# A change to a kernel

A Trainium2 kernel in raw Bass. Each change is traced through the code before it is run; then its result is given, and at the end why.

## The kernel

This version passes the check below. Parts that the changes do not touch are left out, as marked.

~~~python
from contextlib import ExitStack
import concourse.bass as bass
from concourse import mybir
F32 = mybir.dt.float32
U8 = mybir.dt.uint8
ALU = mybir.AluOpType
ACT = mybir.ActivationFunctionType
AX_X = mybir.AxisListType.X
P = 128
NBATCH, SEQ, DM = 8, 256, 256
TILES = NBATCH * SEQ // P
EPS = 1e-5
DIN, NSTATE, TAPS, RANK = 512, 16, 4, 64
CH = DIN // P
HALVES = 2
HB = NBATCH // HALVES
HT = HB * SEQ
HTILES = HT // P
# ... lines 19 to 43 left out
def mamba_block(nc, dram, x_sb, ident, shared, load_next):
    with ExitStack() as ctx:
        def sb(name, shape, dt=F32):
            return ctx.enter_context(nc.sbuf_tensor(name, shape, dt))
        def sem(name):
            return ctx.enter_context(nc.semaphore(name))
        own = carve(shared, MAMBA_SHARED)
        in_w = own["in_w"]
        xp_w = own["xp_w"]
        dt_w = own["dt_w"]
        out_w = sb("out_w", [P, CH, DM])
        cols = sb("cols", [P, 2, NCOLS])
        a_neg = sb("a_neg", [P, 2, CH * NSTATE])
# ... lines 57 to 69 stand in the diff
        gate = sb("gate", [P, CH, HT])
        xc_fwd = sb("xc_fwd", [P, CH, HT])
        xc_tail = own["xc_tail"]
        xc = [[xc_fwd[:, c, :] for c in range(CH)],
              [xc_tail[:, 0, :], xc_tail[:, 1, :], norm_t[:, 0, :], norm_t[:, 1, :]]]
        delta = work
        gated = work
        du = sb("du", [P, CH, HT])
        xdbl = own["xdbl"]
        bc = sb("bc", [P, 2, 2, HT])
        decay = sb("decay", [P, 2, HT])
        inject = sb("inject", [P, 2, HT])
        state = sb("state", [P, 2, HT])
        readout = sb("readout", [P, 2, HT])
        inject_of = [inject[:, 0, :], inject[:, 1, :], xc_fwd[:, 0, :], xc_fwd[:, 1, :]]
        h_of = [state[:, 0, :], state[:, 1, :], xc_fwd[:, 2, :], xc_fwd[:, 3, :]]
        soft_ln = [inject[:, 0, :], inject[:, 1, :], state[:, 0, :], state[:, 1, :]]
# ... lines 87 to 98 stand in the diff
        banks = psum[:, :, :].rearrange("p c n -> p (c n)")
        block = ctx.enter_context(nc.Block())
        def direction(hf, d):
            return hf * 2 + d
        Y_ADDS = NSTATE * CH + 2
        STRIPS = 4
        SCANS = STRIPS + NSTATE * CH
        def by_batch(ap):
            return ap.rearrange("p (b l) -> p b l", b=HB)
        @block.sync
        def _(sp):
            x_tiles = dram["x"].rearrange("(t p) d -> p t d", p=P)
            sp.dma_start(cols[:, :, :], dram["mamba_cols"]).then_inc(s["cols_loaded"], 16)
# ... lines 112 to 118 stand in the diff
            sp.dma_start(out_w[:, :, :], dram["out_w"].rearrange("(c p) n -> p c n", p=P)).then_inc(s["w_loaded"], 16)
            def load_row(kind, slot, d, n):
                rows = bc_dram[d].rearrange("(k n) t -> n k t", k=2)[:, kind:kind + 1, :]
                src = (rows[n:n + 1] if isinstance(n, int) else rows[bass.ds(n, 1)]).partition_broadcast(P)
                sp.dma_start(bc[:, slot, kind:kind + 1, :], src.rearrange("p a k t -> p (a k) t")).then_inc(bc_loaded[kind][slot], 16)
            with sp.Fori(0, HALVES) as hf:
                for d in range(2):
                    sp.wait_ge(s["xdbl_ready"], direction(hf, d) * 2 + 2)
                    sp.dma_start(bc_dram[d], xdbl[RANK:XD, d, :]).then_inc(s["bc_stored"], 16)
                    sp.wait_ge(s["bc_stored"], direction(hf, d) * 16 + 16)
                    for k in range(2):
                        if d:
                            sp.wait_ge(s["inject_ready"], direction(hf, d) * (NSTATE * CH) - (1 - k) * CH)
                        load_row(0, k, d, k)
                    for k in range(2):
                        if d:
                            sp.wait_ge(s["readout_ready"], direction(hf, d) * (NSTATE * CH) - (1 - k) * CH)
                        load_row(1, k, d, k)
                    with sp.Fori(0, NSTATE // 2 - 1) as j:
                        for k in range(2):
                            used = direction(hf, d) * (NSTATE * CH) + j * (2 * CH) + (k + 1) * CH
                            sp.wait_ge(s["inject_ready"], used)
                            load_row(0, k, d, j * 2 + (2 + k))
                            sp.wait_ge(s["readout_ready"], used)
                            load_row(1, k, d, j * 2 + (2 + k))
            sp.wait_ge(s["readout_ready"], HALVES * 2 * NSTATE * CH - 2 * CH)
            load_next(sp)
        @block.gpsimd
        def _(pool):
            pool.memset(pow_c[:, 0, :], EPS).then_inc(s["consts_set"], 1)
# ... lines 149 to 160 stand in the diff
                        pool.wait_ge(s["sp_corr"], dirs * CH + c + 1)
                        pool.tensor_tensor(delta[:, c, :], delta[:, c, :], soft_w[c], ALU.subtract).then_inc(s["sp_diff_pool"], 1)
                    pool.wait_ge(s["delta_ready"], dirs * CH + 1)
                    pool.wait_ge(s["y_added"], dirs * Y_ADDS + 1)
                    pool.tensor_tensor(du[:, 0, :], delta[:, 0, :], xc[d][0], ALU.mult).then_inc(s["du_pool"], 1)
                    with pool.Fori(0, NSTATE // 2) as j:
                        for k in range(2):
                            pool.wait_ge(bc_loaded[0][k], dirs * (8 * NSTATE) + j * 16 + 16)
                            for c in range(CH):
                                if k == 0:
                                    if c == 0:
                                        pool.wait_ge(s["du_pool"], dirs + 1)
                                    else:
                                        pool.wait_ge(s["du_dve"], dirs * (CH - 1) + c)
# ... lines 175 to 180 stand in the diff
            act.activation(a_exp[:, :, :], cols[:, :, C_ALOG:NCOLS], ACT.Exp).then_inc(s["a_exped"], 1)
            with act.Fori(0, HALVES) as hf:
                def conv_first(d, c):
                    at = PAD * 2 if d else 0
                    act.activation(by_batch(xc[d][c]), xpad[:, c, :, at:at + SEQ],
                                   ACT.Identity, bias=cols[:, d, C_CONVB + c:C_CONVB + c + 1],
                                   scale=cols[:, d, C_CONVW + TAPS * c:C_CONVW + TAPS * c + 1]).then_inc(s["conv_first"], 1)
                def conv_silu(d, c):
                    act.wait_ge(s["conv_sum_ready"], direction(hf, d) * CH + c + 1)
                    act.activation(xc[d][c], xc[d][c], ACT.Silu).then_inc(s["xc_ready"], 1)
                def gate_silu(c):
                    act.wait_ge(s["inproj_ready"], hf * (2 * CH) + CH + c + 1)
                    act.activation(gate[:, c, :], sums[c], ACT.Silu).then_inc(s["gate_read"], 1)
                def save_xdbl(d):
                    for b in range(2):
                        act.wait_ge(s["xproj_ready"], direction(hf, d) * 2 + b + 1)
                        src = sums[CH - 1 if d else 0][0:XD, b * BANK:(b + 1) * BANK]
                        act.activation(xdbl[0:XD, d, b * BANK:(b + 1) * BANK], src, ACT.Copy).then_inc(s["xdbl_ready"], 1)
                act.wait_ge(s["tr_ready"], hf * 2 + 2)
                act.activation(norm_t[:, 1, :], sums[1], ACT.Copy).then_inc(s["norm_t_ready"], 1)
                act.wait_ge(s["pads_zero"], 2)
                for c in range(CH):
                    act.wait_ge(s["inproj_ready"], hf * (2 * CH) + c + 1)
                    act.activation(xpad_mid[:, c, :, :], by_batch(sums[c]), ACT.Copy).then_inc(s["xpad_read"], 1)
# ... lines 205 to 222 left out
                for d in range(2):
                    dirs = direction(hf, d)
                    if d:
                        for c in range(0, CH, 2):
                            act.wait_ge(s["y_added"], dirs * Y_ADDS - (CH - 1 - c))
                            act.activation(xpad_mid[:, c, :, :], by_batch(sums[c]), ACT.Copy).then_inc(s["y_saved_act"], 1)
                    def relu_abs(c):
                        act.wait_ge(s["dtproj_ready"], dirs * CH + c + 1)
                        bias = cols[:, d, C_DTB + c:C_DTB + c + 1]
                        act.activation(delta[:, c, :], sums[c], ACT.Relu, bias=bias).then_inc(s["sp_relu"], 1)
                        if d:
                            act.wait_ge(s["readout_ready"], dirs * (NSTATE * CH))
                        act.activation(soft_ln[c], sums[c], ACT.Abs, bias=bias).then_inc(s["sp_abs"], 1)
                    def exponential(c):
                        act.wait_ge(s["sp_abs"], dirs * CH + c + 1)
                        act.activation(du[:, c, :], soft_ln[c], ACT.Exp, scale=-1.0).then_inc(s["sp_exp"], 1)
# ... lines 239 to 246 left out
                    for c in range(CH):
                        act.wait_ge(s["sp_exp"], dirs * CH + c + 1)
                        act.activation(soft_ln[c], du[:, c, :], ACT.Ln, bias=1.0).then_inc(s["sp_ln"], 1)
                    if d == 0:
                        save_xdbl(1)
                    act.wait_ge(s["a_ready"], 1)
                    lo, hi = (1, SEQ) if d == 0 else (0, SEQ - 1)
                    with act.Fori(0, NSTATE // 2) as j:
                        for k in range(2):
                            for c in range(CH):
                                step = k * CH + c
                                if k == 0:
                                    act.wait_ge(s["delta_ready"], dirs * CH + c + 1)
# ... lines 260 to 265 stand in the diff
            with pe.Fori(0, HALVES) as hf:
                def x_proj(d):
                    for b in range(2):
                        for c in range(CH):
                            last = pe.matmul(sums[CH - 1 if d else 0][0:XD, b * BANK:(b + 1) * BANK], xp_w[:, d, c, :],
                                             xc[d][c][:, b * BANK:(b + 1) * BANK], start=c == 0, stop=c == CH - 1)
                        last.then_inc(s["xproj_ready"], 1)
                for c in range(2):
                    for t in range(HTILES):
                        pe.wait_ge(s["norm_ready"], hf * HTILES + t + 1)
                        last = pe.transpose(sums[c][:, t * P:(t + 1) * P], normed[:, t, c * P:(c + 1) * P], ident[:, :])
                    last.then_inc(s["tr_ready"], 1)
                pe.wait_ge(s["in_w_loaded"], 16)
                pe.wait_ge(s["norm_t_ready"], hf * 2 + 2)
                for m in range(2 * CH):
                    if m >= CH:
                        pe.wait_ge(s["xpad_read"], hf * CH + m - CH + 1)
                    for b in range(2):
                        for c in range(2):
                            last = pe.matmul(sums[m % CH][:, b * BANK:(b + 1) * BANK], in_w[:, c, m * P:(m + 1) * P],
                                             norm_t[:, c, b * BANK:(b + 1) * BANK], start=c == 0, stop=c == 1)
                    last.then_inc(s["inproj_ready"], 1)
                pe.wait_ge(s["xdbl_zero"], 1)
                pe.wait_ge(s["xc_ready"], direction(hf, 0) * CH + CH)
                pe.wait_ge(s["gate_read"], hf * CH + 1)
                pe.wait_ge(s["w_loaded"], 48)
                x_proj(0)
                for d in range(2):
                    dirs = direction(hf, d)
                    for c in range(CH):
# ... lines 296 to 302 left out
                        for b in range(2):
                            last = pe.matmul(sums[c][:, b * BANK:(b + 1) * BANK], dt_w[:, d, c * P:(c + 1) * P],
                                             xdbl[:, d, b * BANK:(b + 1) * BANK], start=True, stop=True)
                        last.then_inc(s["dtproj_ready"], 1)
                    pe.wait_ge(s["diag_ready"], 2 * CH)
                    for c in range(CH):
# ... lines 309 to 314 left out
                        for b in range(2):
                            cut = slice(b * BANK, (b + 1) * BANK)
                            last = pe.matmul(sums[c][:, cut], d_diag[:, d, c, :], xc[d][c][:, cut],
                                             start=True, stop=False, skip_group_check=True)
                            if d:
                                y_fwd = xpad_mid[:, c, b * HB // 2:(b + 1) * HB // 2, :]
                                last = pe.matmul(sums[c][:, cut], ident[:, :], y_fwd, start=False, stop=False, skip_group_check=True)
                        if c >= 2:
                            last.then_inc(s["y_added"], 1)
                    with pe.Fori(0, NSTATE // 2) as j:
                        for k in range(2):
                            for c in range(CH):
                                pe.wait_ge(s["readout_ready"], dirs * (NSTATE * CH) + j * (2 * CH) + k * CH + c + 1)
                                for b in range(2):
# ... lines 329 to 342 stand in the diff
            dve.wait_ge(s["cols_loaded"], 16)
            dve.wait_ge(s["ident_loaded"], 16)
            dve.wait_ge(s["a_exped"], 1)
            dve.tensor_scalar(a_neg[:, :, :], a_exp[:, :, :], -1.0, None, ALU.mult).then_inc(s["a_ready"], 1)
            for d in range(2):
# ... lines 348 to 365 stand in the diff
                    dirs = direction(hf, d)
                    for c in range(CH):
                        dve.wait_ge(s["conv_first"], dirs * CH + c + 1)
                        acc = by_batch(xc[d][c])
                        for k in range(1, TAPS):
                            at = PAD * 2 - k if d else k
                            if k > 1:
                                dve.wait_ge(s["conv_step"], dirs * (CH * 2) + c * 2 + k - 1)
                            w = cols[:, d, C_CONVW + TAPS * c + k:C_CONVW + TAPS * c + k + 1]
                            step = dve.scalar_tensor_tensor(out=acc, in0=xpad[:, c, :, at:at + SEQ], scalar=w, in1=acc,
                                                            op0=ALU.mult, op1=ALU.add)
                            step.then_inc(s["conv_sum_ready"] if k == TAPS - 1 else s["conv_step"], 1)
                for d in range(2):
                    dirs = direction(hf, d)
                    if d:
                        for c in range(1, CH, 2):
                            dve.wait_ge(s["y_added"], dirs * Y_ADDS - (CH - 1 - c))
                            dve.tensor_copy(xpad_mid[:, c, :, :], by_batch(sums[c])).then_inc(s["y_saved_dve"], 1)
                    for c in range(CH):
                        dve.wait_ge(s["sp_exp"], dirs * CH + c + 1)
                        dve.tensor_scalar(soft_w[c], du[:, c, :], 1.0, None, ALU.add).then_inc(s["sp_w"], 1)
                        dve.wait_ge(s["sp_w"], dirs * CH + c + 1)
                        dve.scalar_tensor_tensor(out=soft_w[c], in0=soft_w[c], scalar=1.0,
                                                 in1=du[:, c, :], op0=ALU.subtract, op1=ALU.subtract).then_inc(s["sp_corr"], 1)
                        if c % 2:
                            dve.wait_ge(s["sp_corr"], dirs * CH + c + 1)
                            dve.tensor_tensor(delta[:, c, :], delta[:, c, :], soft_w[c], ALU.subtract).then_inc(s["sp_diff_dve"], 1)
# ... lines 393 to 398 left out
                    for c in range(CH):
                        dve.wait_ge(s["sp_diff_dve" if c % 2 else "sp_diff_pool"], dirs * (CH // 2) + c // 2 + 1)
                        dve.wait_ge(s["sp_ln"], dirs * CH + c + 1)
                        dve.tensor_tensor(delta[:, c, :], delta[:, c, :], soft_ln[c], ALU.add).then_inc(s["delta_ready"], 1)
                        if c:
                            dve.wait_ge(s["delta_ready"], dirs * CH + c + 1)
                            dve.tensor_tensor(du[:, c, :], delta[:, c, :], xc[d][c], ALU.mult).then_inc(s["du_dve"], 1)
                    with dve.Fori(0, NSTATE // 2) as j:
                        def scan(step):
# ... lines 408 to 411 left out
                            way = slice(None, None, -1) if d else slice(None)
                            dve.tensor_tensor_scan(h[:, way], decay[:, slot, :][:, way], inject_of[step % CH][:, way],
                                                   0.0, ALU.mult, ALU.add).then_inc(s["strip_and_scan"], 1)
                        def read_out(step):
# ... lines 416 to 419 left out
                            dve.tensor_tensor(readout[:, step % 2, :], h_of[step % CH], bc[:, step // CH, 1, :],
                                              ALU.mult).then_inc(s["readout_ready"], 1)
                        scan(0)
                        for step in range(1, 2 * CH):
                            scan(step)
                            read_out(step - 1)
                        read_out(2 * CH - 1)
                for c in range(CH):
# ... lines 428 to 439 stand in the diff
DC = 192
CK = (P, DC - P)
E0 = 256
NH, DK, LAT, ROPE = 8, 128, 32, 32
KEYW = LAT + ROPE + 1
H4, DH = 4, 64
FF, LR = 1024, 64
FLT_MAX = 3.4028234663852886e38
# ... lines 448 to 469 left out
PER = {
# ... lines 471 to 473 left out
    "stats": 20, "moments": 20, "var": 5, "rstd": 5, "normed": 20, "turned": 10, "turned_act": 5, "turned_dve": 5,
# ... lines 475 to 490 left out
def load_layers(sp, dram, shared, mask_u8, s_in, s_ctx):
    w = carve(shared, WEIGHTS)
    def load(dst, src):
        sp.dma_start(dst, src).then_inc(s_in, 16)
# ... lines 495 to 497 left out
    sp.dma_start(w["ctx"][:, :, :], ctx_rows[:, 0:PT_, :]).then_inc(s_ctx, 16)
# ... lines 499 to 521 left out
def layers_block(nc, dram, x_sb, ident, shared, mask_u8, s_in, s_ctx):
    with ExitStack() as ctx:
        def sb(name, shape, dt=F32):
            return ctx.enter_context(nc.sbuf_tensor(name, shape, dt))
# ... lines 526 to 534 left out
        wq0, wk0, wv0, wo0, wf, w_dq, w_kv, uq_t, uk_t, uv_t, w_o, fold_q = (
            w[n] for n in "wq0 wk0 wv0 wo0 wf w_dq w_kv uq_t uk_t uv_t w_o fold_q".split())
        wq1, wkv1, wlkv1, wo1, u1, v1w, u2, v2w, cols, rows, ctx_sb = (
            w[n] for n in "wq1 wkv1 wlkv1 wo1 u1 v1w u2 v2w cols rows ctx".split())
# ... lines 539 to 565 left out
        stats = sb("lstats", [P, 2, PT_, 6])
# ... lines 567 to 569 left out
        prider = sb("prider", [P, 1])
        half_c = sb("half_c", [P, 4 * PT_])
        rstd = sb("lrstd", [P, 2, PT_])
# ... lines 573 to 611 left out
        def _(sp):
            ctx_rows = dram["ctx"].rearrange("(t p) d -> p t d", p=P)
            out_rows = dram["out"].rearrange("(t p) d -> p t d", p=P)
            def store(it):
                sp.wait_ge(s["x_added"], it * PER["x_added"] + PER["x_added"])
                sp.dma_start(out_rows[:, bass.ds(it * PT_, PT_), :], x_sb[:, bass.ds(it * PT_, PT_), :]).then_inc(s_out, 16)
            with sp.Fori(0, PAIRS - 1) as it:
                sp.wait_ge(s["c_normed"], it * PER["c_normed"] + PT_)
                sp.dma_start(ctx_sb[:, :, :], ctx_rows[:, bass.ds(it * PT_ + PT_, PT_), :]).then_inc(s["c_loaded"], 16)
                store(it)
            store(PAIRS - 1)
            sp.wait_ge(s_out, 16 * PAIRS)
        @block.gpsimd
        def _(pool):
            pool.memset(half_c[:, :], -0.5).then_inc(s_const, 1)
            pool.memset(ones[:, :], 1.0).then_inc(s_const, 1)
            pool.memset(prider[:, :], 0.0).then_inc(s_const, 1)
            pool.wait_ge(s_const, 3)
            def context_norm(j):
                pool.wait_ge(s["c_var"], j * PER["c_var"] + 1)
                pool.tensor_tensor(c_rstd[:, :], c_var[:, :], half_c[:, 0:PT_], ALU.pow).then_inc(s["c_rstd"], 1)
            def context_keys(j):
                pool.wait_ge(s["c_ms"], j * PER["c_ms"] + 1)
                pool.tensor_tensor(c_rms[:, :], c_ms[:, :], half_c[:, :], ALU.pow).then_inc(s["c_rms"], 1)
# ... lines 636 to 638 left out
                pool.tensor_tensor(k, k, c_rms[:, :].unsqueeze(2).broadcast_to([P, 4 * PT_, DH]), ALU.mult).then_inc(s["k1c_normed"], 1)
            def pair(it, more):
                def after(name, k):
                    pool.wait_ge(s[name], it * PER[name] + k)
                def inverse_root(n):
                    after("var", n + 1)
                    pool.tensor_tensor(rstd[:, n % 2, :], var[:, n % 2, :], half_c[:, 0:PT_], ALU.pow).then_inc(s["rstd"], 1)
                def rms_root(k):
                    after("ms", k + 1)
                    pool.tensor_tensor(rms[:, k, :], ms[:, k, :], half_c[:, :], ALU.pow).then_inc(s["rms"], 1)
                def add_bias(n, bias):
                    after("normed", 4 * n + 4)
                    pool.tensor_tensor(prider[:, :], prider[:, :], prider[:, :], ALU.mult)
                    xr = x_sb[:, bass.ds(it * PT_, PT_), :]
                    pool.tensor_tensor(xr, xr, bias.unsqueeze(1).broadcast_to([P, PT_, DM]), ALU.add).then_inc(s["x_biased"], 1)
# ... lines 654 to 678 left out
        def _(act):
# ... lines 680 to 682 left out
            def context_turned(j):
                for dst, g, b, name in ((c0_t, "ln2_g", "ln2_b", "c0_saved"), (c1_t, "lnx_g", "lnx_b", "c1_saved")):
                    for c in range(2):
                        act.wait_ge(s["c_turned"], j * PER["c_turned"] + c + 1)
                        act.activation(dst[0:CK[c], c, :], D[0][0:CK[c], c * BANK:(c + 1) * BANK], ACT.Identity,
# ... lines 688 to 692 left out
            def context_v0(j):
                act.wait_ge(s["v0_mm"], j * PER["v0_mm"] + 1)
                act.activation(v0[:, :, :].rearrange("p t d -> p (t d)"), D[3][:, :], ACT.Copy).then_inc(s["v0_saved"], 1)
            def context_k1(j):
                act.wait_ge(s["k1c_mm"], j * PER["k1c_mm"] + 1)
                act.activation(k1c[:, :, :].rearrange("p t d -> p (t d)"), D[1][:, :], ACT.Copy).then_inc(s["k1c_saved"], 1)
                act.activation(c_sq[:, :], D[1][:, :], ACT.Square).then_inc(s["c_sq"], 1)
            def context_k1_turned(j):
                for c in range(2):
                    act.wait_ge(s["k1c_turned"], j * PER["k1c_turned"] + c + 1)
                    act.activation(k1_t[:, c, :, 0:SEQ], D[1][:, c * BANK:(c + 1) * BANK].rearrange("p (b k) -> p b k", b=2),
                                   ACT.Copy).then_inc(s["k1c_placed"], 1)
            def context_v1(j):
                act.wait_ge(s["v1c_mm"], j * PER["v1c_mm"] + 1)
                act.activation(v1[:, :, 0:2, :], D[3][:, :].rearrange("p (b k n) -> p b k n", b=2, k=2), ACT.Copy).then_inc(s["v1c_saved"], 1)
            def pair(it, more):
                def after(name, k):
                    act.wait_ge(s[name], it * PER[name] + k)
                def turned(n, g=None, b=None):
                    after("turned", 2 * n + 1)
                    if g is None:
                        act.activation(x_t[:, 0, :], TB[:, 0:BANK], ACT.Copy).then_inc(s["turned_act"], 1)
                    else:
                        act.activation(x_t[:, 0, :], TB[:, 0:BANK], ACT.Identity, scale=col(g), bias=col(b)).then_inc(s["turned_act"], 1)
                def exps(quad, sp, n, keys):
# ... lines 718 to 720 left out
                    for r in range(n):
                        act.activation(pe_[:, quad % 2, r * keys:(r + 1) * keys], sp[:, r * keys:(r + 1) * keys], ACT.Exp,
# ... lines 723 to 731 left out
                act.activation(p_t[:, 0, 0:BANK], TB[:, 0:BANK], ACT.Copy).then_inc(s["p0_act"], 1)
                after("ctx0_mm", 1)
                act.activation(o_t[:, 0, :], D[1][:, 0:BANK], ACT.Copy).then_inc(s["ctx0_act"], 1)
# ... lines 735 to 743 left out
                def head_saved(n):
                    after("head_mm", n + 1)
                    act.activation(qh[0:KEYW, n % 4, :], head_bank(n)[0:KEYW, :], ACT.Copy, scale=sc_mla).then_inc(s["head_saved"], 1)
                def quad_turned(quad):
# ... lines 748 to 750 left out
                    act.activation(p_t[:, quad % 2, 0:BANK], TB[:, 0:BANK], ACT.Copy).then_inc(s["pt_act"], 1)
                def o_saved(k):
                    after("pv_mm", k * QUADS + QUADS // 2)
                    act.activation(o_t[:, 0, :], OB[0], ACT.Copy).then_inc(s["o_act"], 1)
# ... lines 755 to 774 left out
                act.activation(v1[:, :, 2:4, :], D[3][:, :].rearrange("p (b k n) -> p b k n", b=2, k=2), ACT.Copy).then_inc(s["v1l_saved"], 1)
                after("q1_turned", 1)
                for odd in range(2):
                    lo = odd * DH
                    act.activation(q1_z[odd][lo:lo + DH, 0, :], TB[lo:lo + DH, 0:BANK], ACT.Copy,
                                   scale=gamma[lo:lo + DH, 0:1]).then_inc(s["q1_act"], 1)
                after("k1l_turned", 1)
                act.activation(k1_t[:, 0, :, SEQ:2 * SEQ], D[3][:, 0:BANK].rearrange("p (b k) -> p b k", b=2), ACT.Copy).then_inc(s["k1l_act"], 1)
# ... lines 783 to 794 left out
                act.activation(p5_t[0:LR, :], D[1][0:LR, 0:BANK], ACT.Copy).then_inc(s["p5_saved"], 1)
                for m in range(FF // P):
                    after("h_mm", m + 1)
                    act.activation(h_sb[:, m, :], [D[0], D[3]][m % 4 // 2][:, m % 2 * BANK:(m % 2 + 1) * BANK],
                                   ACT.Gelu_apprx_tanh, bias=col("b1", m)).then_inc(s["gelu"], 1)
                after("qt_mm", 1)
                act.activation(qt5[0:LR, :], D[1][0:LR, BANK:2 * BANK], ACT.Copy).then_inc(s["qt_saved"], 1)
                if more:
                    context_v1(it + 1)
            context_turned(0)
# ... lines 805 to 812 stand in the diff
            pair(PAIRS - 1, False)
        @block.tensor
        def _(pe):
            pe.wait_ge(s_in, loaded)
            for h in range(NH):
                at = BANK + h * (LAT + 1)
                pe.matmul(D[3][0:LAT + 1, at:at + LAT + 1], uq_t[:, h, :], uk_t[:, h, :], start=True, stop=True)
            for h in range(NH):
                at = h % 4 * LAT
# ... lines 822 to 824 left out
            def rows_times(dst, src_t, w, name, lo=0, n=DM, by_bank=False):
                for t in range(PT_):
                    for c in range(2):
                        last = pe.matmul(dst[:, t * n:(t + 1) * n], src_t[:, c, t * P:(t + 1) * P],
                                         w[:, c, lo:lo + n], start=c == 0, stop=c == 1)
                    if t == PT_ - 1 or (by_bank and t == 1):
                        last.then_inc(s[name], 1)
            def cols_times(dst, w, src_t, name):
                for e in range(2):
                    for c in range(2):
                        last = pe.matmul(dst[:, e * BANK:(e + 1) * BANK], w[:, c, e * P:(e + 1) * P],
                                         src_t[:, c, :], start=c == 0, stop=c == 1)
                    last.then_inc(s[name], 1)
            def turn_rows(dst, src, name, width=DM):
                for c in range(2):
                    w = min(P, width - c * P)
                    for t in range(PT_):
                        last = pe.transpose(dst[0:w, c * BANK + t * P:c * BANK + (t + 1) * P], src[:, t, c * P:c * P + w], ident[:, :])
# ... lines 843 to 859 left out
            def context_v1(j):
                wait("v0_saved", j, 1)
                rows_times(D[3], c1_t, wkv1, "v1c_mm", lo=DM)
            def pair(it, more):
                def after(name, k):
                    wait(name, it, k)
                def turn(n):
                    for c in range(2):
                        for t in range(PT_):
                            if c == 0:
                                after("normed", 4 * n + t + 1)
# ... lines 871 to 999 left out
                rows_times(D[3], x_t, wlkv1, "v1l_mm", lo=DM)
# ... lines 1001 to 1062 left out
                if more:
                    context_v1(it + 1)
            context_turn(0)
            pe.wait_ge(s_set, 2)
            for h in range(NH):
                pe.matmul(D[2][:, 0:DM], buv_rep[:, h, :], w_o[:, h, :], start=h == 0, stop=h == NH - 1)
            for c in range(2):
                pe.matmul(D[2][:, BANK:BANK + DM], bv_rep[:, c, :], wo0[:, c, :], start=c == 0, stop=c == 1)
            pe.wait_ge(s_abs, 1)
            pe.matmul(D[3][:, 0:1], ones[:, :], scales[:, 0:1], start=True, stop=True).then_inc(s_fold, 1)
            pe.wait_ge(s_set, SETUP)
# ... lines 1074 to 1081 stand in the diff
        @block.vector
        def _(dve):
            def context_norm(j):
                def after(name, k):
                    dve.wait_ge(s[name], j * PER[name] + k)
                after("c_loaded", 16)
                for t in range(PT_):
                    dve.bn_stats(c_stats[:, t, :], ctx_sb[:, t, :]).then_inc(s["c_stats"], 1)
                after("c_stats", 4)
                dve.memset(rider[:, 0:1], 0.0)
                for t in range(PT_):
                    dve.bn_aggr(c_moments[:, t, :], c_stats[:, t, :]).then_inc(s["c_moments"], 1)
                after("c_moments", 4)
                dve.tensor_scalar(c_var[:, :], c_moments[:, :, 1], EPS, None, ALU.add).then_inc(s["c_var"], 1)
            def context_scale(j):
                dve.wait_ge(s["c_rstd"], j * PER["c_rstd"] + 1)
                for t in range(PT_):
                    dve.tensor_scalar(c_nrm[:, t, :], ctx_sb[:, t, :], c_moments[:, t, 0:1], c_rstd[:, t:t + 1],
                                      ALU.subtract, ALU.mult).then_inc(s["c_normed"], 1)
            def context_squares(j):
                dve.wait_ge(s["c_sq"], j * PER["c_sq"] + 1)
                dve.tensor_reduce(c_ss[:, :], c_sq[:, :].rearrange("p (a d) -> p a d", d=DH), AX_X, ALU.add).then_inc(s["c_ss"], 1)
                dve.wait_ge(s["c_ss"], j * PER["c_ss"] + 1)
                dve.tensor_scalar(c_ms[:, :], c_ss[:, :], 1.0 / DH, 1e-16, ALU.mult, ALU.max).then_inc(s["c_ms"], 1)
            def pair(it, more):
                def after(name, k):
                    dve.wait_ge(s[name], it * PER[name] + k)
                def tile_of(t, n=1):
                    return x_sb[:, bass.ds(it * PT_ + t, n), :]
                def statistics(n, t):
                    dve.bn_stats(stats[:, n % 2, t, :], tile_of(t).rearrange("p a d -> p (a d)")).then_inc(s["stats"], 1)
                def layernorm(n, twice=False):
                    after("stats", 4 * n + 4)
                    dve.memset(rider[:, 1:2], 0.0)
                    for t in range(PT_):
                        dve.bn_aggr(moments[:, n % 2, t, :], stats[:, n % 2, t, :]).then_inc(s["moments"], 1)
                    after("moments", 4 * n + 4)
                    dve.tensor_scalar(var[:, n % 2, :], moments[:, n % 2, :, 1], 1.0 + EPS if twice else 1.0,
                                      EPS * EPS if twice else EPS, ALU.mult, ALU.add).then_inc(s["var"], 1)
                    after("rstd", n + 1)
                    if n >= 2:
                        after("turned", 2 * (n - 1))
                    for t in range(PT_):
                        dve.tensor_scalar(nrm[:, n % 2, t, :], tile_of(t).rearrange("p a d -> p (a d)"), moments[:, n % 2, t, 0:1],
                                          rstd[:, n % 2, t:t + 1], ALU.subtract, ALU.mult).then_inc(s["normed"], 1)
                def turned(n, g=None, b=None):
# ... lines 1128 to 1131 left out
                    else:
                        dve.tensor_scalar(x_t[:, 1, :], src, col(g, 1), col(b, 1), ALU.mult, ALU.add).then_inc(s["turned_dve"], 1)
                def mean_square(k):
                    after("sq", k + 1)
                    dve.tensor_reduce(ss[:, k, :], sq[:, k, :].rearrange("p (a d) -> p a d", d=DH), AX_X, ALU.add).then_inc(s["ss"], 1)
                    after("ss", k + 1)
                    dve.tensor_scalar(ms[:, k, :], ss[:, k, :], 1.0 / DH, 1e-16, ALU.mult, ALU.max).then_inc(s["ms"], 1)
                def rms_norm(k, src, name):
                    after("rms", k + 1)
                    dve.tensor_tensor(qk_n[:, k, :, :].rearrange("p t (h d) -> p (t h) d", d=DH), src.rearrange("p (a d) -> p a d", d=DH),
                                      rms[:, k, :].unsqueeze(2).broadcast_to([P, 4 * PT_, DH]), ALU.mult).then_inc(s[name], 1)
                def add_to_x(src, name, k, done, n=None):
                    for half in range(2):
                        after(name, k + half + 1)
                        dve.tensor_tensor(tile_of(2 * half, 2), src[:, half * BANK:(half + 1) * BANK].rearrange("p (t d) -> p t d", d=DM),
                                          tile_of(2 * half, 2), ALU.add).then_inc(s["x_added"], 1)
                        if n is not None:
                            after("x_added", done + half + 1)
                            dve.memset(rider[:, 0:1], 0.0)
                            for t in range(2 * half, 2 * half + 2):
# ... lines 1152 to 1158 left out
                dve.tensor_scalar(q0_t[:, 1, :], D[3][:, BANK:2 * BANK], sc_attn0, bqs[:, 1:2], ALU.mult, ALU.add).then_inc(s["q0_dve"], 1)
# ... lines 1160 to 1173 left out
                for half in range(2):
                    after("out0_mm", half + 1)
                    for t in range(2 * half, 2 * half + 2):
                        x_tile = tile_of(t).rearrange("p a d -> p (a d)")
                        dve.scalar_tensor_tensor(out=x_tile, in0=D[3][:, t * DM:(t + 1) * DM], scalar=rinv[:, 0, t:t + 1],
                                                 in1=x_tile, op0=ALU.mult, op1=ALU.add).then_inc(s["x_added"], 1)
                    after("x_added", 2 * half + 2)
                    dve.memset(rider[:, 0:1], 0.0)
                    for t in range(2 * half, 2 * half + 2):
# ... lines 1183 to 1189 left out
                dve.tensor_scalar(kk[0:LAT + ROPE, :], D[1][0:LAT + ROPE, BANK:2 * BANK], col("bkv", 0, LAT + ROPE), None, ALU.add).then_inc(s["kk_saved"], 1)
                after("ckvn_mm", 1)
                dve.tensor_tensor(ckvn[:, :, :], D[0][:, 0:PT_ * LAT].rearrange("p (t d) -> p t d", d=LAT),
                                  row("bdkv", LAT).unsqueeze(1).broadcast_to([P, PT_, LAT]), ALU.add).then_inc(s["ckvn_saved"], 1)
                def quad_max(quad, sp, n, batch=None):
                    after("scored", quad + 1)
                    if batch is not None:
                        keys = sp[:, :].rearrange("p (c k) -> p c k", c=2)[:, :, 0:SEQ]
                        m = mask[:, bass.ds(it * 2 + batch, 1), :].broadcast_to([P, 2, SEQ])
                        dve.tensor_tensor(keys, keys, m, ALU.add).then_inc(s["masked"], 1)
                        after("masked", quad - QUADS + 1)
                    dve.tensor_reduce(negm[:, quad % 2, 0:n], sp[:, :].rearrange("p (r k) -> p r k", r=n), AX_X, ALU.max,
                                      negate=True).then_inc(s["maxed"], 1)
                def quad_norm(quad, n, keys):
# ... lines 1204 to 1206 left out
                    for r in range(n):
                        p_row = pe_[:, quad % 2, r * keys:(r + 1) * keys]
                        dve.tensor_scalar(p_row, p_row, rinv[:, quad % 2, r:r + 1], None, ALU.mult).then_inc(s["p_normed"], 1)
# ... lines 1210 to 1236 left out
                for odd in range(2):
                    lo = odd * DH
                    dve.tensor_scalar(q1_z[odd][lo:lo + DH, 1, :], TB[lo:lo + DH, BANK:2 * BANK], gamma[lo:lo + DH, 0:1], None,
                                      ALU.mult).then_inc(s["q1_dve"], 1)
# ... lines 1241 to 1263 left out
            for h in range(NH):
                last = dve.tensor_scalar(buv_rep[:, h, :], ones[:, :], col("buv", h), None, ALU.mult)
            last.then_inc(s_set, 1)
            for c in range(2):
                last = dve.tensor_scalar(bv_rep[:, c, :], ones[:, :], col("bv", c), None, ALU.mult)
            last.then_inc(s_set, 1)
            context_scale(0)
            dve.tensor_scalar(mask[:, :, :], mask_u8[:, :, :], 1.0, FLT_MAX, ALU.subtract, ALU.mult).then_inc(s_set, 1)
            dve.tensor_scalar(bqs[:, :], cols[:, COLS["bq"][0]:COLS["bq"][0] + 2], sc_attn0, None, ALU.mult).then_inc(s_set, 1)
            dve.scalar_tensor_tensor(out=gamma[:, :], in0=col("qn"), scalar=sc_attn1, in1=col("kn"),
                                     op0=ALU.mult, op1=ALU.mult).then_inc(s_set, 1)
# ... lines 1275 to 1279 left out
            dve.tensor_tensor(row("bo"), D[2][:, 0:DM], row("bo"), ALU.add).then_inc(s_set, 1)
            dve.tensor_tensor(row("bo0"), D[2][:, BANK:BANK + DM], row("bo0"), ALU.add).then_inc(s_set, 1)
            dve.tensor_scalar(scales[:, 1:2], D[3][:, 0:1], 1.0 / (DM * DM), EPS, ALU.mult, ALU.max).then_inc(s_set, 1)
            dve.wait_ge(s_set, 11)
            dve.tensor_scalar(scales[:, 2:3], scales[:, 1:2], 0.5, None, ALU.mult).then_inc(s_set, 1)
            dve.tensor_scalar(scales[:, 3:4], scales[:, 1:2], -0.5, None, ALU.mult).then_inc(s_set, 1)
            dve.wait_ge(s_set, 13)
            flat = wf[:, :, :].rearrange("p c n -> p (c n)")
            dve.tensor_scalar(tern[:, 1, :], flat, scales[:, 2:3], scales[:, 1:2], ALU.is_gt, ALU.mult).then_inc(s_set, 1)
            dve.tensor_scalar(tern[:, 2, :], flat, scales[:, 3:4], scales[:, 1:2], ALU.is_lt, ALU.mult).then_inc(s_set, 1)
            dve.wait_ge(s_set, 15)
            dve.tensor_tensor(flat, tern[:, 1, :], tern[:, 2, :], ALU.subtract).then_inc(s_set, 1)
# ... lines 1292 to 1298 left out
def layout(a):
# ... lines 1300 to 1325 left out
    out = {
# ... lines 1327 to 1332 left out
        "out_w": f[m + "out_proj_w"].T,
# ... lines 1334 to 1349 left out
def decoder_kernel(nc, dram):
    with ExitStack() as ctx:
        x_sb = ctx.enter_context(nc.sbuf_tensor("x_sb", [P, TILES, DM], F32))
# ... lines 1353 to 1357 left out
        mamba_block(nc, dram, x_sb, ident, shared, lambda sp: load_layers(sp, dram, shared, mask_u8, s_in, s_ctx))
        layers_block(nc, dram, x_sb, ident, shared, mask_u8, s_in, s_ctx)
def kernel(**inputs):
# ... lines 1361 to 1365 left out
    for name, v in layout(inputs).items():
        arrays[f"{name}_dram"] = v
        dram[name] = nc.dram_tensor(f"{name}_dram", v.shape, mybir.dt.from_np(v.dtype), kind="ExternalInput").ap()
    dram["out"] = nc.dram_tensor("out_dram", (NBATCH * SEQ, DM), F32, kind="ExternalOutput").ap()
# ... lines 1370 to 1372 left out
~~~

## The check

Each version is built for the chip and then run in the instruction-level simulator with its race detector on. The run must end, and the outputs must be finite and agree with the reference within bounds. A version can fail by a data race, a semaphore race, a deadlock, NaN or inf, wrong values, a read of memory that it has not written, or a refusal by the build. The simulator fills memory that was never written with NaN and refuses most reads of bytes that still belong to an earlier tile.

## Change 1, to the kernel above

~~~diff
--- before.py
+++ after.py
@@ -57,13 +57,14 @@
         a_exp = sb("a_exp", [P, 2, CH * NSTATE])
         d_diag = sb("d_diag", [P, 2, CH, P])
         pow_c = sb("pow_c", [P, 2, HTILES])
-        stats = sb("stats", [P, HTILES, 6])
-        meanvar = sb("meanvar", [P, HTILES, 2])
+        stats = sb("stats", [P, TILES, 6])
+        meanvar = sb("meanvar", [P, TILES, 2])
         rider = sb("rider", [P, 1])
-        vareps = sb("vareps", [P, HTILES])
-        rstd = sb("rstd", [P, HTILES])
+        prider = sb("mamba_prider", [P, 2])
+        vareps = sb("vareps", [P, TILES])
+        rstd = sb("rstd", [P, TILES])
         work = sb("work", [P, CH, HT])
-        normed = work[:, 0:2, :].rearrange("p a (t d) -> p (a t) d", d=DM)
+        normed = sb("normed", [P, HTILES, DM])
         norm_t = own["norm_t"]
         xpad = own["xpad"]
         xpad_mid = xpad[:, :, :, PAD:PAD + SEQ]
@@ -87,12 +88,12 @@
         soft_w = [readout[:, 0, :], readout[:, 1, :], decay[:, 0, :], decay[:, 1, :]]
         psum = ctx.enter_context(nc.psum_tensor("mamba_psum", [P, CH, 2 * BANK], F32))
         bc_dram = nc.dram_tensor("bc_rows", [2, 2 * NSTATE, HT], F32, kind="Internal").ap()
-        names = """x_loaded ident_loaded cols_loaded in_w_loaded w_loaded pads_zero xdbl_zero consts_set a_exped a_ready diag_ready stats_done mean_ready
+        names = """x_first x_second ident_loaded cols_loaded in_w_loaded w_loaded pads_zero xdbl_zero consts_set a_exped a_ready diag_ready stats_done mean_ready
             vareps_ready rstd_ready norm_ready tr_ready norm_t_ready inproj_ready xpad_read gate_read
             conv_first conv_step conv_sum_ready xc_ready xproj_ready xdbl_ready bc_stored b_even b_odd c_even c_odd
             dtproj_ready sp_relu sp_abs sp_exp sp_w sp_corr sp_diff_pool sp_diff_dve sp_ln delta_ready du_pool du_dve
             strip_and_scan decay_ready inject_ready readout_ready y_added y_saved_act y_saved_dve gated_ready
-            outproj_ready x_updated""".split()
+            outproj_ready out_read x_updated""".split()
         s = {n: sem(n) for n in names}
         bc_loaded = [[s["b_even"], s["b_odd"]], [s["c_even"], s["c_odd"]]]
         sums = [psum[:, c, :] for c in range(CH)]
@@ -112,7 +113,7 @@
             sp.dma_start(ident[:, :], dram["ident"]).then_inc(s["ident_loaded"], 16)
             for hf in range(HALVES):
                 lo, hi = hf * HTILES, (hf + 1) * HTILES
-                sp.dma_start(x_sb[:, lo:hi, :], x_tiles[:, lo:hi, :]).then_inc(s["x_loaded"], 16)
+                sp.dma_start(x_sb[:, lo:hi, :], x_tiles[:, lo:hi, :]).then_inc(s[("x_first", "x_second")[hf]], 16)
             sp.dma_start(in_w[:, :, :], dram["in_w"].rearrange("(c p) n -> p c n", p=P)).then_inc(s["in_w_loaded"], 16)
             sp.dma_start(xp_w[:, :, :, :], dram["xp_w"].rearrange("d (c p) n -> p d c n", p=P)).then_inc(s["w_loaded"], 16)
             sp.dma_start(dt_w[:, :, :], dram["dt_w"].rearrange("d p n -> p d n")).then_inc(s["w_loaded"], 16)
@@ -149,12 +150,15 @@
             pool.memset(pow_c[:, 1, :], -0.5).then_inc(s["consts_set"], 1)
             pool.memset(xpad[:, :, :, 0:PAD], 0.0).then_inc(s["pads_zero"], 1)
             pool.memset(xpad[:, :, :, PAD + SEQ:ROW], 0.0).then_inc(s["pads_zero"], 1)
-            pool.wait_ge(s["consts_set"], 2)
+            pool.memset(prider[:, :], 0.0).then_inc(s["consts_set"], 1)
+            pool.wait_ge(s["consts_set"], 3)
+            for hf in range(HALVES):
+                half = slice(hf * HTILES, (hf + 1) * HTILES)
+                pool.wait_ge(s["mean_ready"], (hf + 1) * HTILES)
+                pool.tensor_tensor(vareps[:, half], meanvar[:, half, 1], pow_c[:, 0, :], ALU.add).then_inc(s["vareps_ready"], 1)
+                pool.wait_ge(s["vareps_ready"], hf + 1)
+                pool.tensor_tensor(rstd[:, half], vareps[:, half], pow_c[:, 1, :], ALU.pow).then_inc(s["rstd_ready"], 1)
             with pool.Fori(0, HALVES) as hf:
-                pool.wait_ge(s["mean_ready"], hf * HTILES + HTILES)
-                pool.tensor_tensor(vareps[:, :], meanvar[:, :, 1], pow_c[:, 0, :], ALU.add).then_inc(s["vareps_ready"], 1)
-                pool.wait_ge(s["vareps_ready"], hf + 1)
-                pool.tensor_tensor(rstd[:, :], vareps[:, :], pow_c[:, 1, :], ALU.pow).then_inc(s["rstd_ready"], 1)
                 for d in range(2):
                     dirs = direction(hf, d)
                     for c in range(0, CH, 2):
@@ -175,6 +179,12 @@
                                 step = k * CH + c
                                 pool.wait_ge(s["strip_and_scan"], dirs * SCANS + j * (2 * CH) + step + 1)
                                 pool.tensor_tensor(inject_of[c], du[:, c, :], bc[:, k, 0, :], ALU.mult).then_inc(s["inject_ready"], 1)
+                for g in range(2):
+                    pool.wait_ge(s["out_read"], hf * 2 + g + 1)
+                    pool.tensor_tensor(prider[:, g:g + 1], prider[:, g:g + 1], prider[:, g:g + 1], ALU.mult)
+                    x_rows = x_sb[:, bass.ds(hf * HTILES + 4 * g, 4), :]
+                    pool.tensor_tensor(x_rows, du[:, g, :].rearrange("p (t d) -> p t d", d=DM),
+                                       x_rows, ALU.add).then_inc(s["x_updated"], 1)
         @block.scalar
         def _(act):
             act.wait_ge(s["cols_loaded"], 16)
@@ -260,6 +270,10 @@
                                 act.wait_ge(s["strip_and_scan"], dirs * SCANS + j * (2 * CH) + step + 3)
                                 act.activation(by_batch(decay[:, c % 2, :])[:, :, lo:hi], by_batch(delta[:, c, :])[:, :, lo:hi],
                                                ACT.Exp, scale=a_neg[:, d, bass.ds(j * 2 + (c * NSTATE + k), 1)]).then_inc(s["decay_ready"], 1)
+                for g in range(2):
+                    act.wait_ge(s["outproj_ready"], hf * 2 + g + 1)
+                    act.activation(du[:, g, :], sums[2 + g], ACT.Copy).then_inc(s["out_read"], 1)
+                act.wait_ge(s["x_updated"], hf * 2 + 2)
         @block.tensor
         def _(pe):
             pe.wait_ge(s["ident_loaded"], 16)
@@ -329,14 +343,13 @@
                                     last = pe.matmul(sums[c][:, b * BANK:(b + 1) * BANK], ident[:, :],
                                                      readout[:, c % 2, b * BANK:(b + 1) * BANK], start=False, stop=False, skip_group_check=True)
                                 last.then_inc(s["y_added"], 1)
-                pe.wait_ge(s["gated_ready"], hf * CH + 2)
-                for g in range(HTILES // 4):
-                    pe.wait_ge(s["gated_ready"], hf * CH + CH)
-                    for t in range(4 * g, 4 * g + 4):
-                        dst = banks[:, t * DM:(t + 1) * DM]
-                        for c in range(CH):
-                            last = pe.matmul(dst, gated[:, c, t * P:(t + 1) * P], out_w[:, c, :], start=c == 0, stop=c == CH - 1)
-                    last.then_inc(s["outproj_ready"], 1)
+                pe.wait_ge(s["gated_ready"], hf * CH + CH)
+                for t in range(HTILES):
+                    dst = sums[2 + t // 4][:, t % 4 * DM:(t % 4 + 1) * DM]
+                    for c in range(CH):
+                        last = pe.matmul(dst, gated[:, c, t * P:(t + 1) * P], out_w[:, c, :], start=c == 0, stop=c == CH - 1)
+                    if t % 4 == 3:
+                        last.then_inc(s["outproj_ready"], 1)
         @block.vector
         def _(dve):
             dve.memset(xdbl[XD:P, :, :], 0.0).then_inc(s["xdbl_zero"], 1)
@@ -348,18 +361,21 @@
                 for c in range(CH):
                     dve.tensor_scalar(d_diag[:, d, c, :], ident[:, :], cols[:, d, C_D + c:C_D + c + 1], None,
                                       ALU.mult).then_inc(s["diag_ready"], 1)
-            dve.wait_ge(s["x_loaded"], 16 * HALVES)
+            for hf in range(HALVES):
+                dve.wait_ge(s[("x_first", "x_second")[hf]], 16)
+                for t in range(hf * HTILES, (hf + 1) * HTILES):
+                    dve.bn_stats(stats[:, t, :], x_sb[:, t, :]).then_inc(s["stats_done"], 1)
+                dve.wait_ge(s["stats_done"], (hf + 1) * HTILES)
+                for t in range(hf * HTILES, (hf + 1) * HTILES):
+                    dve.bn_aggr(meanvar[:, t, :], stats[:, t, :]).then_inc(s["mean_ready"], 1)
             with dve.Fori(0, HALVES) as hf:
-                for t in range(HTILES):
-                    dve.bn_stats(stats[:, t, :], x_sb[:, bass.ds(hf * HTILES + t, 1), :].rearrange("p a d -> p (a d)")).then_inc(s["stats_done"], 1)
-                dve.wait_ge(s["stats_done"], hf * HTILES + HTILES)
+                dve.wait_ge(s["rstd_ready"], hf + 1)
                 dve.memset(rider[:, :], 0.0)
                 for t in range(HTILES):
-                    dve.bn_aggr(meanvar[:, t, :], stats[:, t, :]).then_inc(s["mean_ready"], 1)
-                dve.wait_ge(s["rstd_ready"], hf + 1)
-                for t in range(HTILES):
-                    dve.tensor_scalar(normed[:, t, :], x_sb[:, bass.ds(hf * HTILES + t, 1), :].rearrange("p a d -> p (a d)"),
-                                      meanvar[:, t, 0:1], rstd[:, t:t + 1], ALU.subtract, ALU.mult).then_inc(s["norm_ready"], 1)
+                    tile = hf * HTILES + t
+                    dve.tensor_scalar(normed[:, t, :], x_sb[:, bass.ds(tile, 1), :].rearrange("p a d -> p (a d)"),
+                                      meanvar[:, bass.ds(tile, 1), 0], rstd[:, bass.ds(tile, 1)],
+                                      ALU.subtract, ALU.mult).then_inc(s["norm_ready"], 1)
                 dve.wait_ge(s["tr_ready"], hf * 2 + 1)
                 dve.tensor_copy(norm_t[:, 0, :], sums[0]).then_inc(s["norm_t_ready"], 1)
                 for d in range(2):
@@ -428,12 +444,6 @@
                     dve.wait_ge(s["y_added"], hf * (2 * Y_ADDS) + 2 * Y_ADDS - (CH - 1 - c))
                     dve.scalar_tensor_tensor(out=gated[:, c, :], in0=sums[c], scalar=0.5, in1=gate[:, c, :],
                                              op0=ALU.mult, op1=ALU.mult).then_inc(s["gated_ready"], 1)
-                for g in range(HTILES // 4):
-                    dve.wait_ge(s["outproj_ready"], hf * (HTILES // 4) + g + 1)
-                    x_rows = x_sb[:, bass.ds(hf * HTILES + 4 * g, 4), :]
-                    dve.tensor_tensor(x_rows, banks[:, g * 4 * DM:(g + 1) * 4 * DM].rearrange("p (t d) -> p t d", d=DM),
-                                      x_rows, ALU.add).then_inc(s["x_updated"], 1)
-                dve.wait_ge(s["x_updated"], hf * (HTILES // 4) + HTILES // 4)
 SETUP = 18
 PAIRS = NBATCH // 2
 PT_, PTOK = 2 * SEQ // P, 2 * SEQ
@@ -805,8 +815,8 @@
             context_k0(0)
             context_v0(0)
             context_k1(0)
+            context_v1(0)
             context_k1_turned(0)
-            context_v1(0)
             act.wait_ge(s_set, SETUP)
             with act.Fori(0, PAIRS - 1) as it:
                 pair(it, True)
@@ -1074,8 +1084,8 @@
             context_k0(0)
             context_v0(0)
             context_k1(0)
+            context_v1(0)
             context_k1_turn(0)
-            context_v1(0)
             with pe.Fori(0, PAIRS - 1) as it:
                 pair(it, True)
             pair(PAIRS - 1, False)
~~~

### Trace

1. Hunks in order.
   - Allocations: `stats`, `meanvar`, `vareps` and `rstd` grow from 8 to 16 tiles. `prider` [P, 2] is new. `normed` becomes its own [P, 8, 256] buffer instead of a view of `work`.
   - Names: `x_loaded` splits into `x_first` and `x_second`, and `out_read` is added.
   - SP: each half of x increments its own semaphore.
   - Pool preamble: third `consts_set` increment, and statistics for both halves before the loop.
   - Pool loop tail: adds `du[:, g, :]` to x_sb and increments `x_updated`.
   - ACT tail: copies `sums[2 + g]` to `du`, then waits on `x_updated`.
   - PE: the output projection goes to sums[2] and sums[3] instead of sums[0] and sums[1].
   - DVE: statistics are hoisted, normalisation uses `bass.ds(tile, 1)` scalars, and the x update is removed.
   - Layers: `context_v1(0)` goes before the k1 turn on ACT and PE.

2. Space. Added: normed 8192 B, stats 192, meanvar 64, vareps 32, rstd 32, prider 8.
   - Private buffers: out_w 4096, cols about 736 (if NCOLS is 92), a_neg and a_exp 1024, d_diag 4096, the small ones about 716. The five 16384 B buffers (work, gate, xc_fwd, du, bc) give 81920, normed 8192, and decay, inject, state and readout 32768. The sum is about 133548.
   - x_sb 16384, ident 512, and mask_u8 about 2048 make 152492.
   - The Mamba part of `shared` by use: in_w 8192, xp_w 3072, dt_w 4096, norm_t, xc_tail and xdbl 24576, xpad about 16768, together 56704. The total is about 209196 B against about 208 KiB.
   - It fits by about 3.7 KiB if `shared` is sized by the Mamba part. The WEIGHTS sizes are left out, so the total stays open as a risk.

3. Input semaphores. DVE waits `x_first` ≥ 16, then `x_second` ≥ 16, each raised by one DMA. The Trainium skill's DMA page says only the full 16 means that the data landed, and each semaphore has one transfer, so no mixed fill can occur. No printed line still names `x_loaded`.

4. Statistics. For hf=0, bn_stats covers tiles 0–7, the wait is `stats_done` ≥ 8, and bn_aggr brings `mean_ready` to 8. For hf=1 the tiles are 8–15 and both counts reach 16.
   - Pool waits 8, reads meanvar[:, 0:8, 1] with pow_c[:, 0, :] of width 8, and raises `vareps_ready` to 1. It waits for 1 before the pow, so `rstd_ready` is 1. The second half gives 16, 2, 2.
   - DVE may write meanvar tiles 8–15 while Pool reads tiles 0–7. The bytes are disjoint.
   - Does DVE read meanvar without waiting for its own write? `dve.wait_ge(s["rstd_ready"], hf + 1)` follows Pool's wait on `mean_ready` ≥ (hf+1)*8, which covers those tiles.

5. Normalisation operands. `tile` runs 0..7, then 8..15. `meanvar[:, bass.ds(tile, 1), 0]` and `rstd[:, bass.ds(tile, 1)]` are each [P, 1] and share a dtype, F32, as two pointer scalars of one instruction must. A register-offset scalar is already used on ACT with `a_neg[:, d, bass.ds(...)]`. No printed DVE line has one, and the Trainium skill does not say that DVE refuses it.

6. Reuse of `normed`. Are hf=0's transposes done before DVE rewrites it for hf=1? DVE's gating waits on `y_added` come from PE matmuls issued after those transposes, and PE matmuls complete in program order. Dropping the alias with `work` also means that DVE's early write for hf=1 cannot touch `gated`, which PE may still be reading.

7. Output projection. t=0..3 write sums[2] (1024 floats, two banks), and t=4..7 write sums[3]. `outproj_ready` rises at t=3 and t=7: 1 and 2, then 3 and 4.
   - A matmul output of 256 floats stays in one bank. Its four-matmul group is finished before the next group starts in that bank, so the clearing of written bits harms no open sum.
   - DVE's last reads of these banks are covered by `pe.wait_ge(s["gated_ready"], hf * CH + CH)`.
   - ACT reads sums[2] while PE writes sums[3]: different banks.

8. ACT overwrites `du[:, 0:2, :]`. Last readers are Pool's injects. Inject → scan → readout → y_added → gated → outproj_ready closes that for every step. `out_read` counts 1, 2, then 3, 4, matching Pool's `hf * 2 + g + 1`.

9. Next half against ACT and Pool.
   - PE transposes of hf=1 go to sums[0] and sums[1], all gated already, while ACT may still read sums[3]. These banks differ.
   - In-projection m=2 writes sums[2]. PE first waits `norm_t_ready` ≥ 4, whose ACT increment comes after `act.wait_ge(s["x_updated"], hf * 2 + 2)`, thus after both ACT reads.
   - The same ACT wait protects `du` from `exponential` in hf=1 while Pool reads it.
   - `delta` (work) is rewritten by ACT after `outproj_ready` has shown that PE is done with `gated`.

10. x_sb. Pool writes tiles hf*8+4g..+3. For hf=0 these are 0..7, while DVE may read tiles 8..15. DVE's own reads of 0..7 precede the whole chain to `out_read`. Pool's knowledge of the loaded data goes through `mean_ready`. With DVE's wait removed, ACT's final wait for 4 keeps the block open until the updates land. Shapes agree: 1024 splits as (4, 256), and t%4*DM matches the row order. Every new Pool operand is in SBUF; the PSUM read is ACT's.

11. `prider`. The memset is covered by `consts_set` ≥ 3. Column g is squared in place once per half: 0*0 stays 0. Is half 1's read ordered behind half 0's write? Half 0's work lies behind `x_updated`, which ACT awaits before anything leading to `sp_corr` of hf=1. The value reaches no output.

12. Could the new tail deadlock? Pool waits for ACT, ACT for PE, PE for DVE's gating, and DVE for PE's `y_added`, which needs readouts whose injects Pool already issued. ACT then waits on Pool's two adds, which need only ACT's two copies. No cycle appears.

13. Layers reorder. PE: k1, v1, k1_turn. ACT: k1, v1, k1_turned. The two sides match.
    - PE's `context_v1(0)` waits `v0_saved` 1, so D[3] is free. c1_t was already needed by k1, and the setup values in D[3] were read before the SETUP wait (that line is in the left-out numbering, but v0 wrote D[3] earlier anyway).
    - The k1 turn writes D[1] after c_sq → c_ms → c_rms → `k1c_normed`. The PE wait itself is left out.
    - New question: `v1c_saved` no longer implies `k1c_placed`, so can pair(0) overwrite D[1] early? ACT's `turned(0)` inside pair comes after `context_k1_turned(0)` on a strict FIFO, and PE matmuls on x_t need that result before D[1] is used for the ctx0 products. The exact waits are left out. The printed ones close it.

14. Weighing. The riskiest new access is ACT's read of sums[2] and sums[3] with its write of du across the half boundary; `act.wait_ge(s["x_updated"], hf * 2 + 2)` ahead of `norm_t_ready` closes it. What remains is the tight SBUF total with WEIGHTS unseen, the dynamic pointer scalars on DVE, and hidden waits on D[1] in the layers. No printed line leads to a failure, so the forecast is a pass.

Verdict before the run: it passes the check (chance of passing: 80 in 100).

### Result

The version passed the check.

## Why change 1 passed

A near version failed with a semaphore race:

~~~text
SemaphoreRace: DVE (I-1249) waits for semaphore $102 x_loaded >= 16, which can be met by SP (I-54) (incremented it to 16) and also by SP (I-55) (incremented it to 32): on hardware the wait may pass after either.
~~~

From that version to this one:

~~~diff
--- before.py
+++ after.py
@@ -61,5 +61,5 @@
         meanvar = sb("meanvar", [P, TILES, 2])
         rider = sb("rider", [P, 1])
-        prider = sb("mamba_prider", [P, 1])
+        prider = sb("mamba_prider", [P, 2])
         vareps = sb("vareps", [P, TILES])
         rstd = sb("rstd", [P, TILES])
@@ -89,5 +89,5 @@
         psum = ctx.enter_context(nc.psum_tensor("mamba_psum", [P, CH, 2 * BANK], F32))
         bc_dram = nc.dram_tensor("bc_rows", [2, 2 * NSTATE, HT], F32, kind="Internal").ap()
-        names = """x_loaded ident_loaded cols_loaded in_w_loaded w_loaded pads_zero xdbl_zero consts_set a_exped a_ready diag_ready stats_done mean_ready
+        names = """x_first x_second ident_loaded cols_loaded in_w_loaded w_loaded pads_zero xdbl_zero consts_set a_exped a_ready diag_ready stats_done mean_ready
             vareps_ready rstd_ready norm_ready tr_ready norm_t_ready inproj_ready xpad_read gate_read
             conv_first conv_step conv_sum_ready xc_ready xproj_ready xdbl_ready bc_stored b_even b_odd c_even c_odd
@@ -114,5 +114,5 @@
             for hf in range(HALVES):
                 lo, hi = hf * HTILES, (hf + 1) * HTILES
-                sp.dma_start(x_sb[:, lo:hi, :], x_tiles[:, lo:hi, :]).then_inc(s["x_loaded"], 16)
+                sp.dma_start(x_sb[:, lo:hi, :], x_tiles[:, lo:hi, :]).then_inc(s[("x_first", "x_second")[hf]], 16)
             sp.dma_start(in_w[:, :, :], dram["in_w"].rearrange("(c p) n -> p c n", p=P)).then_inc(s["in_w_loaded"], 16)
             sp.dma_start(xp_w[:, :, :, :], dram["xp_w"].rearrange("d (c p) n -> p d c n", p=P)).then_inc(s["w_loaded"], 16)
@@ -182,5 +182,5 @@
                 for g in range(2):
                     pool.wait_ge(s["out_read"], hf * 2 + g + 1)
-                    pool.tensor_tensor(prider[:, :], prider[:, :], prider[:, :], ALU.mult).then_inc(s["consts_set"], 1)
+                    pool.tensor_tensor(prider[:, g:g + 1], prider[:, g:g + 1], prider[:, g:g + 1], ALU.mult)
                     x_rows = x_sb[:, bass.ds(hf * HTILES + 4 * g, 4), :]
                     pool.tensor_tensor(x_rows, du[:, g, :].rearrange("p (t d) -> p t d", d=DM),
@@ -363,5 +363,5 @@
                                       ALU.mult).then_inc(s["diag_ready"], 1)
             for hf in range(HALVES):
-                dve.wait_ge(s["x_loaded"], 16 * hf + 16)
+                dve.wait_ge(s[("x_first", "x_second")[hf]], 16)
                 for t in range(hf * HTILES, (hf + 1) * HTILES):
                     dve.bn_stats(stats[:, t, :], x_sb[:, t, :]).then_inc(s["stats_done"], 1)
~~~

The easiest place to break was loading x, because DVE now starts statistics on the first half while the second half's DMA may still be in flight. In the near version both SP transfers incremented `x_loaded`, and DVE waited with `dve.wait_ge(s["x_loaded"], 16 * hf + 16)`. The message says the wait for 16 can be met by SP (I-54) or SP (I-55). These are likely the two x transfers, since their increments reach 16 and 32.

The passing version gives each transfer its own semaphore through `s[("x_first", "x_second")[hf]]`, and DVE waits for 16 on each. Only one DMA can raise each count, so 16 means that half has landed.

The kernel before the change also shared `x_loaded`, but its only wait was `16 * HALVES`, which is 32. That needs every increment of both transfers.

The deciding rule is in the message, and the Trainium skill's "DMA: Bandwidth & Descriptors" page agrees. A DMA's engines finish independently, so early increments of a later DMA can fill the count while the earlier data is incomplete. By that page the near version could read stale x on a chip; not run there.

At the other end, `act.wait_ge(s["x_updated"], hf * 2 + 2)` keeps ACT from rewriting `du` while Pool still reads it, and keeps PE's next in-projection off sums[2] and sums[3].

The trace in hindsight. The forecast was right. Step 3 decided the point that the near version got wrong: one transfer per semaphore, so no mixed fill. Steps 8 to 10 close the new ACT and Pool tail with printed waits, except that step 8's links from inject to scan and from scan to readout rest on left-out lines in `scan` and `read_out`. The space sum recounts to 133548, 152492, 56704 and 209196 B, with `NCOLS`, the `mask_u8` size and the size of `shared` assumed. Step 13 rested on left-out lines: its "The printed ones close it" overreaches, since the waits before D[1] is reused are not printed. The result settles for the build that the space suffices and that DVE takes `bass.ds` pointer scalars, and for the simulator that the layers reorder is free of races in this run.

To carry over. When a wait for all of several DMAs on one semaphore is split into earlier waits per transfer, check that each transfer in flight has its own semaphore, because a partial count does not say which transfer landed.
